# A change to a kernel

A Trainium2 kernel in raw Bass. Each change is traced through the code before it is run; then its result is given, and at the end why.

## The inputs

From the reference program:

~~~python
kernel_name = 'mk_xattn_ffn_d1_seqx_r4_7cec41'
~~~

The reference program's inputs, by name, type and shape:

~~~text
x: float32 [32, 256, 256]
ctx_1024: float32 [32, 77, 256]
mask_BxS2_bk0: bool [32, 77]
L0_xattn_ln_x_g: float32 [256]
L0_xattn_ln_x_b: float32 [256]
L0_xattn_ln_l_g: float32 [256]
L0_xattn_ln_l_b: float32 [256]
L0_xattn_q_gamma: float32 [64]
L0_xattn_k_gamma: float32 [64]
L0_xattn_W_q: float32 [256, 256]
L0_xattn_W_kv: float32 [256, 512]
L0_xattn_W_out: float32 [256, 256]
L0_xattn_b_out: float32 [256]
L0_ffn_gate_weight: float32 [8, 256]
L0_ffn_gate_bias: float32 [8]
L0_ffn_up_weights: float32 [8, 128, 256]
L0_ffn_down_weights: float32 [8, 256, 128]
L0_ffn_shared_up_weight: float32 [512, 256]
L0_ffn_shared_down_weight: float32 [256, 512]
~~~

## The kernel

This version passes the check below. Parts that the changes do not touch are left out, as marked.

~~~python
from contextlib import ExitStack
import concourse.bass as bass
from concourse import mybir
F32 = mybir.dt.float32
F32R = mybir.dt.float32r
U8 = mybir.dt.uint8
ALU = mybir.AluOpType
ACT = mybir.ActivationFunctionType
AX_X = mybir.AxisListType.X
LN_EPS = 1e-5
RMS_EPS = 1e-8
MASKED = 3.0e38
ROUTED_SCALE = 2.5
DMA = 16
def build(nc, x, ctx_in, mask, g_x, b_x, g_l, b_l, q_gamma, k_gamma, w_q, w_kv, w_out, b_out,
          gate_t, gate_bias, up_t, down_t, out):
    B, S, D = x.shape
    C = ctx_in.shape[1]
    P = 128
    DH = q_gamma.shape[0]
    H = D // DH
    T = S // P
    FT = D // P
    KEYS = S + C
    CH = 3
    KC = KEYS // CH
    KPAD = KEYS + KEYS % 2
    E = gate_t.shape[1]
    F = up_t.shape[1] // P
    FS = F - E
    PAIRS = F // 2
    SP_PAIRS = FS // 2
    U = T * H
    G = E // 4
    assert KC * CH == KEYS and KC <= P and D == 256 and S == 256 and 2 * DH == P and FS == 4
    ACC = 1 + 2 * E
    with ExitStack() as stack:
        def sb(name, shape, dt=F32):
            return stack.enter_context(nc.sbuf_tensor(name, shape, dt))
        def sem(name):
            return stack.enter_context(nc.semaphore(name))
        ident = sb("ident", [P, P])
        head_sel = sb("head_sel", [P, 2])
        lower = sb("lower", [P, E, E])
# ... lines 45 to 49 left out
        gam_qk = sb("gam_qk", [P, 1])
        bout_row = sb("bout_row", [P, D])
        gbias = sb("gbias", [P, E])
# ... lines 53 to 73 left out
        q_hi, q_lo = sb("q_hi", [P, FT, S], F32R), sb("q_lo", [P, FT, S], F32R)
        q_sq = sb("q_sq", [P, FT, S])
        q_norm = sb("q_norm", [P, U])
        q_scale = sb("q_scale", [P, U])
        k_sq = sb("k_sq", [KC, CH, D])
        k_sum = sb("k_sum", [KC, CH * H])
        k_norm = sb("k_norm", [KC, CH * H])
        k_scale = sb("k_scale", [KC, CH * H])
        k_rms = sb("k_rms", [KC, CH, D])
        v_sb = sb("v_sb", [KC, CH, D])
        k_hi, k_lo = sb("k_hi", [P, FT, KPAD], F32R), sb("k_lo", [P, FT, KPAD], F32R)
# ... lines 85 to 101 left out
        exp_neg = sb("exp_neg", [P, T, E])
        sig_den = sb("sig_den", [P, T, E])
        score = sb("score", [P, T, E])
        biased = sb("biased", [P, T, E])
        pair_hi = sb("pair_hi", [P, T * G, 2])
        pair_lo = sb("pair_lo", [P, T * G, 2])
        top1 = sb("top1", [P, T * G])
        mid_a = sb("mid_a", [P, T * G])
        mid_b = sb("mid_b", [P, T * G])
        top2 = sb("top2", [P, T * G])
        group_sum = sb("group_sum", [P, T, G])
        group_sel = sb("group_sel", [P, T, G])
        in_group = sb("in_group", [P, T, E])
        above = sb("above", [P, T, E, E])
        tied = sb("tied", [P, T, E, E])
        tied_low = sb("tied_low", [P, T, E, E])
        beats = sb("beats", [P, T, E, E])
        rank = sb("rank", [P, T, E])
        picked = sb("picked", [P, T, E])
        pick_sum = sb("pick_sum", [P, T])
        pick_eps = sb("pick_eps", [P, T])
        pick_inv = sb("pick_inv", [P, T])
        route_w = sb("route_w", [P, T, E])
# ... lines 125 to 131 left out
        attn_ps = stack.enter_context(nc.psum_tensor("attn_ps", [P, 4, 512], F32))
        up_ps = stack.enter_context(nc.psum_tensor("up_ps", [P, 2, 512], F32))
        down_ps = stack.enter_context(nc.psum_tensor("down_ps", [P, 2, 512], F32))
# ... lines 135 to 141 left out
        lnt_ps, q_ps, kv_ps, qn_ps, kt_ps = sem("lnt_ps"), sem("q_ps"), sem("kv_ps"), sem("qn_ps"), sem("kt_ps")
        score_ps, pt_ps, pv_ps = sem("score_ps"), sem("pt_ps"), sem("pv_ps")
        at_ps, out_ps, x2t_ps, logit_ps = sem("at_ps"), sem("out_ps"), sem("x2t_ps"), sem("logit_ps")
        up_done, down_done = sem("up_done"), sem("down_done")
        ln_full_done = sem("ln_full_done")
        q_hi_done, q_sq_done = sem("q_hi_done"), sem("q_sq_done")
        k_sq_done, v_done, k_hi_done = sem("k_sq_done"), sem("v_done"), sem("k_hi_done")
        prob_done, pt_done = sem("prob_done"), sem("pt_done")
        at_hi_done, x2_hi_done, exp_neg_done = sem("at_hi_done"), sem("x2_hi_done"), sem("exp_neg_done")
        relu_done, relu2_done = sem("relu_done"), sem("relu2_done")
        ln1_step, var1_done, x_hat_done, mask_done = sem("ln1_step"), sem("var1_done"), sem("x_hat_done"), sem("mask_done")
        ln_hi_done, q_lo_done, q_norm_done = sem("ln_hi_done"), sem("q_lo_done"), sem("q_norm_done")
        k_sum_done, k_norm_done, k_rms_done, k_lo_done = sem("k_sum_done"), sem("k_norm_done"), sem("k_rms_done"), sem("k_lo_done")
        masked_done, neg_max_done = sem("masked_done"), sem("neg_max_done")
        row_inv_done, attn_done, at_lo_done, x1_done = sem("row_inv_done"), sem("attn_done"), sem("at_lo_done"), sem("x1_done")
        ln2_step, var2_done, x2_hat_done, x2_lo_done = sem("ln2_step"), sem("var2_done"), sem("x2_hat_done"), sem("x2_lo_done")
# ... lines 158 to 163 stand in the diff
        block = stack.enter_context(nc.Block())
        def steps(eng, step):
# ... lines 166 to 200 left out
        def _(pe):
            def split_product(out_ap, stationary, moving, first, last):
                (s_hi, s_lo), (m_hi, m_lo) = stationary, moving
                nc.tensor.matmul(out_ap, s_hi, m_hi, start=first, stop=False)
                nc.tensor.matmul(out_ap, s_hi, m_lo, start=False, stop=False)
                return nc.tensor.matmul(out_ap, s_lo, m_hi, start=False, stop=last)
            def transpose_ln(b, first):
                pe.wait_ge(x_hat_done, b + 1)
                for ft in range(FT):
                    if not first:
                        pe.wait_ge(pt_done, b * U - (2 if ft == 0 else 1))
                    for t in range(T):
# ... lines 213 to 232 stand in the diff
                                         (w_hi[:, k, D:3 * D], w_lo[:, k, D:3 * D]), k == 0, k == FT - 1)
                last.then_inc(kv_ps, 1)
            def sum_q_squares(b, first):
                pe.wait_ge(q_sq_done, b + 1)
# ... lines 237 to 250 stand in the diff
                        last = nc.tensor.transpose(attn_ps[:, ft, c * KC:(c + 1) * KC],
                                                   k_rms[:, c, ft * P:(ft + 1) * P], ident[0:KC, 0:KC])
                    last.then_inc(kt_ps, 1)
            def scores(b, u):
# ... lines 255 to 264 left out
            def transpose_probs(b, u):
# ... lines 266 to 270 left out
                for c in range(CH):
                    last = nc.tensor.transpose(attn_ps[0:KC, (u + 2) % 3, c * P:(c + 1) * P],
                                               probs[:, u, c * KC:(c + 1) * KC], ident[:])
                last.then_inc(pt_ps, 1)
            def probs_times_v(b, u, first):
                if u == 0:
                    pe.wait_ge(q_norm_done, b + 1)
                    if not first:
                        pe.wait_ge(exp_neg_done, b)
                pe.wait_ge(pt_done, b * U + u + 1)
                h = u % H
                for c in range(CH):
                    last = nc.tensor.matmul(attn_ps[:, 3, u * DH:(u + 1) * DH],
# ... lines 284 to 286 left out
            def transpose_attn(b):
                pe.wait_ge(attn_done, b + 1)
                pe.wait_ge(pt_done, b * U + U)
                for t in range(T):
                    for ft in range(FT):
                        last = nc.tensor.transpose(attn_ps[:, 0, ft * S + t * P:ft * S + (t + 1) * P],
                                                   attn[:, t * H + 2 * ft:t * H + 2 * ft + 2, :], ident[:])
                last.then_inc(at_ps, 1)
            def project_out(b):
                pe.wait_ge(at_hi_done, b + 1)
                pe.wait_ge(at_lo_done, b + 1)
                for t in range(T):
                    for k in range(FT):
                        cols = slice(t * P, (t + 1) * P)
# ... lines 301 to 310 stand in the diff
                                                   x2_hat[:, t, ft * P:(ft + 1) * P], ident[:])
                last.then_inc(x2t_ps, 1)
            def router(b):
                pe.wait_ge(x2_hi_done, b + 1)
                pe.wait_ge(x2_lo_done, b + 1)
                for t in range(T):
                    for k in range(FT):
                        cols = slice(t * P, (t + 1) * P)
                        last = split_product(attn_ps[:, 3, t * E:(t + 1) * E], (x2_hi[:, k, cols], x2_lo[:, k, cols]),
                                             (gate_hi[:, k, :], gate_lo[:, k, :]), k == 0, k == FT - 1)
                last.then_inc(logit_ps, 1)
# ... lines 322 to 327 stand in the diff
                    for k in range(FT):
                        cols = slice((2 * p + j) * P, (2 * p + j + 1) * P)
                        last = split_product(up_ps[:, p % 2, j * S:(j + 1) * S], (up_hi[:, k, cols], up_lo[:, k, cols]),
                                             (x2_hi[:, k, :], x2_lo[:, k, :]), k == 0, k == FT - 1)
                last.then_inc(up_done, 1)
            def hidden(f, t):
                cols = slice((f % 2) * S + t * P, (f % 2) * S + (t + 1) * P)
                slot = (f // 2) % HID_RING
                return hid_hi[:, slot, cols], hid_lo[:, slot, cols]
            def down_shared(b, t, first):
                if t == 0:
                    pe.wait_ge(hid_hi_done, b * PAIRS + SP_PAIRS)
                    pe.wait_ge(hid_lo_done, b * PAIRS + SP_PAIRS)
                    if not first:
                        pe.wait_ge(acc_done, b * ACC)
                for f in range(FS):
                    last = split_product(down_ps[:, 0, t * D:(t + 1) * D], hidden(f, t),
# ... lines 345 to 352 stand in the diff
                    pe.wait_ge(acc_done, b * ACC + 2 * e - 1)
                elif not first:
                    pe.wait_ge(acc_done, b * ACC - 2)
# ... lines 356 to 359 left out
            def step(b, experts, following):
                first = isinstance(b, int) and b == 0
                f, f_first = (b - 1, isinstance(b, int) and b == 1)
                def ffn(what, n):
                    if experts:
                        if what == "up":
                            up(f, n, f_first)
                        elif what == "shared":
                            down_shared(f, n, f_first)
# ... lines 369 to 427 stand in the diff
            down_expert(B - 1, 3, False)
            up(B - 1, 5, False)
            for e in range(4, E):
                down_expert(B - 1, e, False)
        @block.scalar
        def _(act):
            def split_hi(n, dst, src):
                nc.scalar.activation(dst, src, ACT.Copy).then_inc(w_hi_done, 1)
            def ln_full(b, first):
# ... lines 437 to 444 left out
                last.then_inc(ln_full_done, 1)
            def q_out(b, first):
                act.wait_ge(q_ps, b + 1)
# ... lines 448 to 462 stand in the diff
                    act.wait_ge(kt_ps, b * FT + ft + 1)
                    if not first:
                        act.wait_ge(score_ps, b * U)
                    nc.scalar.activation(k_hi[:, ft, 0:KEYS], attn_ps[:, ft, 0:KEYS], ACT.Copy,
                                         scale=gam_qk[:]).then_inc(k_hi_done, 1)
            def softmax(b, u, first):
                act.wait_ge(neg_max_done, b * T + u // H + 1)
                if not first:
                    act.wait_ge(pt_ps, b * U - U + u + 1)
                    act.wait_ge(row_inv_done, b)
                nc.scalar.activation(probs[:, u, :], masked[:, u, :], ACT.Exp, bias=neg_max[:, u:u + 1],
                                     scale=q_scale[:, u:u + 1], accum_out=row_sum[:, u:u + 1]).then_inc(prob_done, 1)
            def pt_out(b, u, first):
                act.wait_ge(pt_ps, b * U + u + 1)
                if not first or u >= PT_RING:
                    act.wait_ge(pv_ps, b * U + u + 1 - PT_RING)
                nc.scalar.activation(probs_t[:, u % PT_RING, :], attn_ps[0:KC, (u + 2) % 3, 0:CH * P],
                                     ACT.Copy).then_inc(pt_done, 1)
            def attn_high(b, first):
# ... lines 482 to 484 left out
                nc.scalar.activation(at_hi[:], attn_ps[:, 0, :].rearrange("p (f s) -> p f s", f=FT),
                                     ACT.Copy).then_inc(at_hi_done, 1)
            def x2_high(b, first):
# ... lines 488 to 494 stand in the diff
                act.wait_ge(logit_ps, b + 1)
                if not first:
                    act.wait_ge(router_step, (b - 1) * ROUTER_STEPS + 1)
                nc.scalar.activation(exp_neg[:], attn_ps[:, 3, 0:T * E].rearrange("p (t e) -> p t e", t=T),
                                     ACT.Exp, scale=-1.0).then_inc(exp_neg_done, 1)
            def hidden(b, p, first):
                act.wait_ge(up_done, b * PAIRS + p + 1)
                nc.scalar.activation(relu_sb[:, p % 2, :], up_ps[:, p % 2, :], ACT.Relu).then_inc(relu_done, 1)
                act.wait_ge(relu_done, b * PAIRS + p + 1)
                if not first or p >= 2:
                    act.wait_ge(hid_hi_done, b * PAIRS + p - 1)
                    act.wait_ge(hid_lo_done, b * PAIRS + p - 1)
                nc.scalar.activation(relu2[:, p % 2, :], relu_sb[:, p % 2, :], ACT.Square).then_inc(relu2_done, 1)
            def step(b, experts, following):
# ... lines 509 to 550 stand in the diff
            def carry():
                nc.vector.memset(carrier[:], 0.0)
            def layer_norm1(b, first):
# ... lines 554 to 583 left out
            def ln_high(b, first):
                dve.wait_ge(ln_full_done, b + 1)
                if not first:
                    dve.wait_ge(kv_ps, b * CH)
                nc.vector.tensor_copy(ln_hi[:], ln_t[:]).then_inc(ln_hi_done, 1)
# ... lines 589 to 595 stand in the diff
                if not first:
# ... lines 597 to 627 stand in the diff
                    if not first:
                        dve.wait_ge(prob_done, b * U - U + u + 2)
# ... lines 630 to 634 left out
            def negate_max(b, t):
                cols = slice(t * H, (t + 1) * H)
                dve.wait_ge(masked_done, b * U + (t + 1) * H)
# ... lines 638 to 646 stand in the diff
                    dve.wait_ge(at_ps, b)
                nc.vector.tensor_tensor(attn[:], attn_ps[:, 3, :].rearrange("p (u d) -> p u d", d=DH),
                                        row_inv[:].unsqueeze(2).to_broadcast([P, U, DH]), ALU.mult).then_inc(attn_done, 1)
            def attn_low(b):
                dve.wait_ge(at_hi_done, b + 1)
                nc.vector.tensor_tensor(at_lo[:], attn_ps[:, 0, :].rearrange("p (f s) -> p f s", f=FT), at_hi[:],
                                        ALU.subtract).then_inc(at_lo_done, 1)
# ... lines 654 to 670 left out
            def normalize2(b, first):
# ... lines 672 to 674 left out
                for t in range(T):
                    last = nc.vector.tensor_scalar(x2_hat[:, t, :], x1[:, t, :], mv2[:, t, 0:1], rstd2[:, t:t + 1],
                                                   ALU.subtract, ALU.mult)
                last.then_inc(x2_hat_done, 1)
            def x2_low(b):
# ... lines 680 to 743 stand in the diff
                if p >= HID_RING or not first:
                    dve.wait_ge(down_done, b * (E + 1) + used)
                nc.vector.tensor_copy(hid_hi[:, p % HID_RING, :], relu2[:, p % 2, :]).then_inc(hid_hi_done, 1)
            def add_shared(b, first):
                dve.wait_ge(down_done, b * (E + 1) + 1)
                if not first:
                    dve.wait_ge(stored, b * DMA)
                nc.vector.tensor_tensor(acc[:], down_ps[:, 0, :].rearrange("p (t d) -> p t d", d=D), x1[:],
                                        ALU.add).then_inc(acc_done, 1)
# ... lines 753 to 763 left out
            def step(b, experts, following):
                first = isinstance(b, int) and b == 0
                f, f_first = b - 1, isinstance(b, int) and b == 1
                def high(p):
                    if experts:
                        hidden_high(f, p, f_first)
# ... lines 770 to 820 stand in the diff
                    last = nc.vector.memset(head_sel[h * DH:(h + 1) * DH, block_head:block_head + 1], float(h == block_head))
            last.then_inc(head_sel_done, 1)
            layer_norm1(0, True)
            dve.wait_ge(vectors_in, 10 * DMA)
            nc.vector.tensor_tensor(gam_qk[:], gam_q[:], gam_k[:], ALU.mult).then_inc(gamma_done, 1)
            normalize1(0, True)
            dve.wait_ge(w_hi_done, 1)
# ... lines 828 to 841 stand in the diff
            add_expert(f, 1)
            hidden_high(f, 4, False)
# ... lines 844 to 849 left out
        def _(pool):
            def inverse_root(dst, src, done):
                nc.gpsimd.tensor_tensor(dst, src, minus_half[0:src.shape[0], 0:src.shape[1]], ALU.pow).then_inc(done, 1)
# ... lines 853 to 860 left out
            def residual(b, first):
# ... lines 862 to 864 left out
                nc.gpsimd.tensor_tensor(x_res[:], x_in[:], bout_row[:].unsqueeze(1).to_broadcast([P, T, D]),
                                        ALU.add).then_inc(x_res_done, 1)
            def q_scales(b, first):
                pool.wait_ge(q_norm_done, b + 1)
# ... lines 869 to 879 stand in the diff
                    pool.wait_ge(x2_hat_done, b)
                inverse_root(rstd2[:], var2[:], rstd2_done)
# ... lines 882 to 885 left out
            def step(b, experts, following):
                first = isinstance(b, int) and b == 0
# ... lines 888 to 895 stand in the diff
                low(4)
                low(5)
                if following:
# ... lines 899 to 905 stand in the diff
            for h in range(2):
                rows = slice(h * DH, (h + 1) * DH)
# ... lines 908 to 922 left out
                                    pattern=[[-1, P]], channel_multiplier=1).then_inc(consts, 1)
            rstd_first(0, True)
# ... lines 925 to 931 stand in the diff
_INS = ["x", "ctx", "mask", "g_x", "b_x", "g_l", "b_l", "q_gamma", "k_gamma", "w_q", "w_kv", "w_out", "b_out",
        "gate_t", "gate_bias", "up_t", "down_t"]
# ... lines 934 to 941 left out
    up, down = np.asarray(L0_ffn_up_weights), np.asarray(L0_ffn_down_weights)
    experts, inner, dim = up.shape
# ... lines 944 to 960 left out
~~~

## The check

Each version is built for the chip and then run in the instruction-level simulator with its race detector on. The run must end, and the outputs must be finite and agree with the reference within bounds. A version can fail by a data race, a semaphore race, a deadlock, NaN or inf, wrong values, a read of memory that it has not written, or a refusal by the build. The simulator fills memory that was never written with NaN and refuses most reads of bytes that still belong to an earlier tile.

## Change 1, to the kernel above

~~~diff
--- before.py
+++ after.py
@@ -158,6 +158,7 @@
         router_step, hid_hi_done, acc_done = sem("router_step"), sem("hid_hi_done"), sem("acc_done")
         rstd1_done, ln_lo_done, x_res_done = sem("rstd1_done"), sem("ln_lo_done"), sem("x_res_done")
         q_scale_done, k_scale_done, rstd2_done, hid_lo_done = sem("q_scale_done"), sem("k_scale_done"), sem("rstd2_done"), sem("hid_lo_done")
+        PARTS = (slice(1, 3), slice(0, 1))
         LN1_STEPS = 2 * (T + 1)
         LN2_STEPS = 2 * T
         ROUTER_STEPS = 23
@@ -213,20 +214,20 @@
                         nc.tensor.transpose(attn_ps[:, 1 + ft, t * P:(t + 1) * P], x_hat[:, t, ft * P:(ft + 1) * P], ident[:])
                     nc.tensor.transpose(attn_ps[:, 1 + ft, S:KEYS], c_hat[:, ft * P:(ft + 1) * P],
                                         ident[0:C, 0:C]).then_inc(lnt_ps, 1)
-            def project_q(b):
-                pe.wait_ge(ln_hi_done, b + 1)
-                pe.wait_ge(ln_lo_done, b + 1)
+            def project_q(b, experts):
+                if experts:
+                    pe.wait_ge(acc_done, (b - 2) * ACC + ACC - 2)
                 for ft in range(FT):
                     for k in range(FT):
                         cols = slice(ft * P, (ft + 1) * P)
-                        last = split_product(attn_ps[:, 0, ft * S:(ft + 1) * S],
+                        last = split_product(down_ps[:, 1, ft * S:(ft + 1) * S],
                                              (w_hi[:, k, cols], w_lo[:, k, cols]),
                                              (ln_hi[:, k, 0:S], ln_lo[:, k, 0:S]), k == 0, k == FT - 1)
                 last.then_inc(q_ps, 1)
             def project_kv(b, c):
-                if c == 0:
-                    pe.wait_ge(q_sq_done, b + 1)
-                    pe.wait_ge(q_lo_done, b + 1)
+                if c == 1:
+                    pe.wait_ge(ln_hi_done, b + 1)
+                    pe.wait_ge(ln_lo_done, b + 1)
                 rows = slice(c * KC, (c + 1) * KC)
                 for k in range(FT):
                     last = split_product(attn_ps[0:KC, c, :], (ln_hi[:, k, rows], ln_lo[:, k, rows]),
@@ -237,14 +238,14 @@
                 if first:
                     pe.wait_ge(head_sel_done, 1)
                 if not first:
-                    pe.wait_ge(x1_done, b)
+                    pe.wait_ge(x2_lo_done, b)
                 for t in range(T):
                     for ft in range(FT):
                         last = nc.tensor.matmul(attn_ps[:, 3, t * H + 2 * ft:t * H + 2 * ft + 2],
                                                 q_sq[:, ft, t * P:(t + 1) * P], head_sel[:], start=True, stop=True)
                 last.then_inc(qn_ps, 1)
             def transpose_k(b):
-                pe.wait_ge(k_rms_done, b + 1)
+                pe.wait_ge(k_rms_done, b * CH + CH)
                 pe.wait_ge(v_done, b + 1)
                 for ft in range(FT):
                     for c in range(CH):
@@ -301,10 +302,8 @@
                         last = split_product(attn_ps[:, 3, t * D:(t + 1) * D], (at_hi[:, k, cols], at_lo[:, k, cols]),
                                              (w_hi[:, k, 3 * D:4 * D], w_lo[:, k, 3 * D:4 * D]), k == 0, k == FT - 1)
                 last.then_inc(out_ps, 1)
-            def transpose_x2(b, following):
+            def transpose_x2(b):
                 pe.wait_ge(x2_hat_done, b + 1)
-                if following:
-                    pe.wait_ge(q_norm_done, b + 2)
                 for t in range(T):
                     for ft in range(FT):
                         last = nc.tensor.transpose(attn_ps[:, 3, ft * S + t * P:ft * S + (t + 1) * P],
@@ -322,6 +321,9 @@
             def up(b, p, first):
                 if first and p == 0:
                     pe.wait_ge(w_lo_done, 3)
+                if p == 0:
+                    pe.wait_ge(x2_hi_done, b + 1)
+                    pe.wait_ge(x2_lo_done, b + 1)
                 if p >= 2 or not first:
                     pe.wait_ge(relu_done, b * PAIRS + p - 1)
                 for j in range(2):
@@ -345,8 +347,11 @@
                                          (down_hi[:, f, :], down_lo[:, f, :]), f == 0, f == FS - 1)
                 if t == T - 1:
                     last.then_inc(down_done, 1)
-            def down_expert(b, e, first):
+            def down_expert(b, e, first, following=True):
                 f = FS + e
+                if e == 0 and following:
+                    pe.wait_ge(q_sq_done, b + 2)
+                    pe.wait_ge(q_lo_done, b + 2)
                 pe.wait_ge(hid_hi_done, b * PAIRS + f // 2 + 1)
                 pe.wait_ge(hid_lo_done, b * PAIRS + f // 2 + 1)
                 if e > 0:
@@ -369,59 +374,74 @@
                         else:
                             down_expert(f, n, f_first)
                 ffn("up", 0)
+                sum_q_squares(b, first)
+                if experts:
+                    router(f)
+                transpose_k(b)
                 ffn("up", 1)
-                transpose_k(b)
                 ffn("up", 2)
-                scores(b, 0)
-                scores(b, 1)
+                for u in range(4):
+                    scores(b, u)
                 ffn("shared", 0)
-                scores(b, 2)
-                scores(b, 3)
-                ffn("shared", 1)
                 scores(b, 4)
                 scores(b, 5)
-                ffn("up", 3)
+                ffn("shared", 1)
                 scores(b, 6)
                 scores(b, 7)
+                ffn("up", 3)
+                transpose_probs(b, 0)
                 ffn("down", 0)
-                fill = [("down", 1), ("up", 4), ("down", 2), ("down", 3), ("up", 5), ("down", 4), None, ("down", 5)]
-                for u in range(U):
-                    transpose_probs(b, u)
-                    if fill[u]:
-                        ffn(*fill[u])
-                    if u:
-                        probs_times_v(b, u - 1, first)
-                probs_times_v(b, U - 1, first)
+                transpose_probs(b, 1)
+                probs_times_v(b, 0, first)
+                ffn("down", 1)
+                transpose_probs(b, 2)
+                probs_times_v(b, 1, first)
+                ffn("up", 4)
+                transpose_probs(b, 3)
+                probs_times_v(b, 2, first)
+                ffn("down", 2)
+                transpose_probs(b, 4)
+                probs_times_v(b, 3, first)
+                ffn("up", 5)
+                transpose_probs(b, 5)
+                probs_times_v(b, 4, first)
+                ffn("down", 3)
+                transpose_probs(b, 6)
+                probs_times_v(b, 5, first)
+                ffn("down", 4)
+                transpose_probs(b, 7)
+                probs_times_v(b, 6, first)
                 if following:
                     transpose_ln(b + 1, False)
+                probs_times_v(b, 7, first)
+                ffn("down", 5)
+                transpose_attn(b)
                 ffn("down", 6)
-                transpose_attn(b)
                 ffn("down", 7)
                 project_out(b)
                 if following:
-                    project_q(b + 1)
                     project_kv(b + 1, 1)
-                    sum_q_squares(b + 1, False)
                     project_kv(b + 1, 2)
-                transpose_x2(b, following)
-                if following:
                     project_kv(b + 1, 0)
-                router(b)
+                transpose_x2(b)
+                if following:
+                    project_q(b + 1, experts)
             pe.wait_ge(consts, 1)
             transpose_ln(0, True)
             pe.wait_ge(w_lo_done, 1)
-            project_q(0)
             project_kv(0, 1)
-            sum_q_squares(0, True)
             project_kv(0, 2)
             project_kv(0, 0)
+            project_q(0, False)
             steps(pe, step)
-            for p in range(3):
-                up(B - 1, p, False)
+            up(B - 1, 0, False)
+            router(B - 1)
+            up(B - 1, 1, False)
+            up(B - 1, 2, False)
             for t in range(T):
                 down_shared(B - 1, t, False)
             up(B - 1, 3, False)
-            down_expert(B - 1, 0, False)
+            down_expert(B - 1, 0, False, False)
             down_expert(B - 1, 1, False)
             up(B - 1, 4, False)
             down_expert(B - 1, 2, False)
@@ -448,15 +468,18 @@
                 if not first:
                     act.wait_ge(score_ps, b * U)
                     act.wait_ge(qn_ps, b)
-                qv = attn_ps[:, 0, :].rearrange("p (f s) -> p f s", f=FT)
+                qv = down_ps[:, 1, :].rearrange("p (f s) -> p f s", f=FT)
                 nc.scalar.activation(q_hi[:], qv, ACT.Copy).then_inc(q_hi_done, 1)
                 nc.scalar.activation(q_sq[:], qv, ACT.Square).then_inc(q_sq_done, 1)
-            def kv_out(b, first):
-                act.wait_ge(kv_ps, b * CH + CH)
-                if not first:
-                    act.wait_ge(k_sum_done, b)
+            def k_squares(b, part, first):
+                act.wait_ge(kv_ps, b * CH + 2 + part)
+                if not first:
+                    act.wait_ge(k_sum_done, b * 2)
+                nc.scalar.activation(k_sq[:, PARTS[part], :], attn_ps[0:KC, PARTS[part], 0:D],
+                                     ACT.Square).then_inc(k_sq_done, 1)
+            def v_out(b, first):
+                if not first:
                     act.wait_ge(pv_ps, b * U)
-                nc.scalar.activation(k_sq[:], attn_ps[0:KC, 0:CH, 0:D], ACT.Square).then_inc(k_sq_done, 1)
                 nc.scalar.activation(v_sb[:], attn_ps[0:KC, 0:CH, D:2 * D], ACT.Copy).then_inc(v_done, 1)
             def k_high(b, first):
                 for ft in range(FT):
@@ -488,7 +511,6 @@
                 act.wait_ge(x2t_ps, b + 1)
                 if not first:
                     act.wait_ge(up_done, b * PAIRS)
-                    act.wait_ge(logit_ps, b)
                 nc.scalar.activation(x2_hi[:], attn_ps[:, 3, :].rearrange("p (f s) -> p f s", f=FT),
                                      ACT.Copy).then_inc(x2_hi_done, 1)
             def router_exp(b, first):
@@ -509,42 +531,57 @@
                 first = isinstance(b, int) and b == 0
                 f, f_first = b - 1, isinstance(b, int) and b == 1
                 ffn = (lambda p: hidden(f, p, f_first)) if experts else (lambda p: None)
-                kv_out(b, first)
                 if first:
                     act.wait_ge(up_in, DMA)
                     split_hi(1, up_hi[:], up_stage[:])
+                ffn(0)
+                if experts:
+                    router_exp(f, f_first)
+                k_high(b, first)
+                if first:
                     act.wait_ge(down_in, DMA)
                     split_hi(2, down_hi[:], down_stage[:])
-                ffn(0)
                 ffn(1)
-                k_high(b, first)
                 ffn(2)
                 for u in range(4):
                     softmax(b, u, first)
+                softmax(b, 4, first)
                 ffn(3)
-                for u in range(4, U):
-                    softmax(b, u, first)
-                for u in range(U):
+                pt_out(b, 0, first)
+                softmax(b, 5, first)
+                pt_out(b, 1, first)
+                softmax(b, 6, first)
+                softmax(b, 7, first)
+                pt_out(b, 2, first)
+                ffn(4)
+                pt_out(b, 3, first)
+                pt_out(b, 4, first)
+                ffn(5)
+                for u in range(5, U):
                     pt_out(b, u, first)
-                    if u == 2:
-                        ffn(4)
-                    if u == 5:
-                        ffn(5)
                 if following:
                     ln_full(b + 1, False)
                 attn_high(b, first)
                 if following:
+                    k_squares(b + 1, 0, False)
+                    k_squares(b + 1, 1, False)
+                x2_high(b, first)
+                if following:
+                    v_out(b + 1, False)
                     q_out(b + 1, False)
-                x2_high(b, first)
-                router_exp(b, first)
             act.wait_ge(weights_in, 4 * DMA)
             nc.scalar.activation(gate_hi[:], gate_stage[:], ACT.Copy)
             split_hi(0, w_hi[:], w_stage[:])
             act.wait_ge(vectors_in, 10 * DMA)
             ln_full(0, True)
+            k_squares(0, 0, True)
+            k_squares(0, 1, True)
+            v_out(0, True)
             q_out(0, True)
             steps(act, step)
-            for p in range(PAIRS):
+            hidden(B - 1, 0, False)
+            router_exp(B - 1, False)
+            for p in range(1, PAIRS):
                 hidden(B - 1, p, False)
         @block.vector
         def _(dve):
@@ -589,7 +626,7 @@
             def q_low(b):
                 dve.wait_ge(q_hi_done, b + 1)
                 dve.wait_ge(q_sq_done, b + 1)
-                nc.vector.tensor_tensor(q_lo[:], attn_ps[:, 0, :].rearrange("p (f s) -> p f s", f=FT), q_hi[:],
+                nc.vector.tensor_tensor(q_lo[:], down_ps[:, 1, :].rearrange("p (f s) -> p f s", f=FT), q_hi[:],
                                         ALU.subtract).then_inc(q_lo_done, 1)
             def q_norms(b, first):
                 dve.wait_ge(qn_ps, b + 1)
@@ -597,31 +634,32 @@
                     dve.wait_ge(q_scale_done, b)
                 nc.vector.tensor_scalar(q_norm[:], attn_ps[:, 3, 0:U], DH * RMS_EPS * RMS_EPS, None,
                                         ALU.max).then_inc(q_norm_done, 1)
-            def k_norms(b, first):
-                dve.wait_ge(k_sq_done, b + 1)
-                nc.vector.tensor_reduce(k_sum[:], k_sq[:].rearrange("p c (h d) -> p (c h) d", d=DH), AX_X,
+            def k_norms(b, part, first):
+                cs = PARTS[part]
+                cols = slice(cs.start * H, cs.stop * H)
+                dve.wait_ge(k_sq_done, b * 2 + part + 1)
+                nc.vector.tensor_reduce(k_sum[:, cols], k_sq[:, cs, :].rearrange("p c (h d) -> p (c h) d", d=DH), AX_X,
                                         ALU.add).then_inc(k_sum_done, 1)
-                dve.wait_ge(k_sum_done, b + 1)
-                if not first:
-                    dve.wait_ge(k_scale_done, b)
-                nc.vector.tensor_scalar(k_norm[:], k_sum[:], 1.0 / DH, RMS_EPS * RMS_EPS, ALU.mult,
+                dve.wait_ge(k_sum_done, b * 2 + part + 1)
+                if not first:
+                    dve.wait_ge(k_scale_done, b * 2)
+                nc.vector.tensor_scalar(k_norm[:, cols], k_sum[:, cols], 1.0 / DH, RMS_EPS * RMS_EPS, ALU.mult,
                                         ALU.max).then_inc(k_norm_done, 1)
-            def k_normalize(b, first):
-                dve.wait_ge(k_scale_done, b + 1)
+            def k_normalize(b, part, first):
+                dve.wait_ge(k_scale_done, b * 2 + part + 1)
                 dve.wait_ge(v_done, b + 1)
                 if not first:
                     dve.wait_ge(kt_ps, b * FT)
-                for c in range(CH):
-                    last = nc.vector.tensor_tensor(
+                for c in range(PARTS[part].start, PARTS[part].stop):
+                    nc.vector.tensor_tensor(
                         k_rms[:, c, :].rearrange("p (h d) -> p h d", d=DH),
                         attn_ps[0:KC, c, 0:D].rearrange("p (h d) -> p h d", d=DH),
-                        k_scale[:, c * H:(c + 1) * H].unsqueeze(2).to_broadcast([KC, H, DH]), ALU.mult)
-                last.then_inc(k_rms_done, 1)
-            def k_low(b):
-                for ft in range(FT):
-                    dve.wait_ge(k_hi_done, b * FT + ft + 1)
-                    nc.vector.scalar_tensor_tensor(k_lo[:, ft, 0:KEYS], attn_ps[:, ft, 0:KEYS], gam_qk[:],
-                                                   k_hi[:, ft, 0:KEYS], ALU.mult, ALU.subtract).then_inc(k_lo_done, 1)
+                        k_scale[:, c * H:(c + 1) * H].unsqueeze(2).to_broadcast([KC, H, DH]),
+                        ALU.mult).then_inc(k_rms_done, 1)
+            def k_low(b, ft):
+                dve.wait_ge(k_hi_done, b * FT + ft + 1)
+                nc.vector.scalar_tensor_tensor(k_lo[:, ft, 0:KEYS], attn_ps[:, ft, 0:KEYS], gam_qk[:],
+                                               k_hi[:, ft, 0:KEYS], ALU.mult, ALU.subtract).then_inc(k_lo_done, 1)
             def mask_scores(b, u, first):
                 if u % 2 == 0:
                     dve.wait_ge(score_ps, b * U + u + 2)
@@ -638,9 +676,10 @@
                 dve.wait_ge(q_scale_done, b + 1)
                 nc.vector.scalar_tensor_tensor(neg_max[:, cols], row_max[:, cols], -1.0, q_scale[:, cols],
                                                ALU.mult, ALU.mult).then_inc(neg_max_done, 1)
-            def attn_out(b, first):
+            def invert_sums(b):
                 dve.wait_ge(prob_done, b * U + U)
                 nc.vector.reciprocal(row_inv[:], row_sum[:]).then_inc(row_inv_done, 1)
+            def attn_out(b, first):
                 dve.wait_ge(row_inv_done, b + 1)
                 dve.wait_ge(pv_ps, b * U + U)
                 if not first:
@@ -680,64 +719,70 @@
                 dve.wait_ge(x2_hi_done, b + 1)
                 nc.vector.tensor_tensor(x2_lo[:], attn_ps[:, 3, :].rearrange("p (f s) -> p f s", f=FT), x2_hi[:],
                                         ALU.subtract).then_inc(x2_lo_done, 1)
-            def route(b):
-                k = b * ROUTER_STEPS
-                n = [0]
-                def then(ins, needs=None):
-                    n[0] += 1
-                    ins.then_inc(router_step, 1)
-                def after(count):
-                    dve.wait_ge(router_step, k + count)
-                dve.wait_ge(exp_neg_done, b + 1)
-                then(nc.vector.tensor_scalar(sig_den[:], exp_neg[:], 1.0, None, ALU.add))
-                after(1)
-                then(nc.vector.reciprocal(score[:], sig_den[:]))
-                after(2)
-                then(nc.vector.tensor_tensor(biased[:], score[:], gbias[:].unsqueeze(1).to_broadcast([P, T, E]), ALU.add))
-                after(3)
+            def route(b, *levels):
+                for level in levels:
+                    route_level(b, level)
+            def route_level(b, level):
+                upto = (0, 1, 2, 3, 5, 8, 9, 10, 12, 13, 15, 16, 17, 18, 19, 20, 21, 22, 23)
                 quad = biased[:].rearrange("p t (g a c) -> p (t g) a c", a=2, c=2)
-                then(nc.vector.tensor_tensor(pair_hi[:], quad[:, :, :, 0], quad[:, :, :, 1], ALU.max))
-                then(nc.vector.tensor_tensor(pair_lo[:], quad[:, :, :, 0], quad[:, :, :, 1], ALU.min))
-                after(5)
-                then(nc.vector.tensor_tensor(top1[:], pair_hi[:, :, 0], pair_hi[:, :, 1], ALU.max))
-                then(nc.vector.tensor_tensor(mid_a[:], pair_hi[:, :, 0], pair_hi[:, :, 1], ALU.min))
-                then(nc.vector.tensor_tensor(mid_b[:], pair_lo[:, :, 0], pair_lo[:, :, 1], ALU.max))
-                after(8)
-                then(nc.vector.tensor_tensor(top2[:], mid_a[:], mid_b[:], ALU.max))
-                after(9)
-                then(nc.vector.tensor_tensor(group_sum[:].rearrange("p t g -> p (t g)"), top1[:], top2[:], ALU.add))
-                after(10)
-                then(nc.vector.tensor_tensor(group_sel[:, :, 0], group_sum[:, :, 0], group_sum[:, :, 1], ALU.is_ge))
-                then(nc.vector.tensor_tensor(group_sel[:, :, 1], group_sum[:, :, 0], group_sum[:, :, 1], ALU.is_lt))
-                after(12)
-                then(nc.vector.tensor_tensor(in_group[:].rearrange("p t (g q) -> p (t g) q", g=G),
-                                             biased[:].rearrange("p t (g q) -> p (t g) q", g=G),
-                                             group_sel[:].rearrange("p t g -> p (t g)").unsqueeze(2).to_broadcast([P, T * G, E // G]),
-                                             ALU.mult))
-                after(13)
                 other = in_group[:].unsqueeze(2).to_broadcast([P, T, E, E])
                 own = in_group[:].unsqueeze(3).to_broadcast([P, T, E, E])
-                then(nc.vector.tensor_tensor(above[:], other, own, ALU.is_gt))
-                then(nc.vector.tensor_tensor(tied[:], other, own, ALU.is_equal))
-                after(15)
-                then(nc.vector.tensor_tensor(tied_low[:], tied[:], lower[:].unsqueeze(1).to_broadcast([P, T, E, E]), ALU.mult))
-                after(16)
-                then(nc.vector.tensor_tensor(beats[:], above[:], tied_low[:], ALU.add))
-                after(17)
-                then(nc.vector.tensor_reduce(rank[:], beats[:], AX_X, ALU.add))
-                after(18)
-                then(nc.vector.scalar_tensor_tensor(picked[:], rank[:], 2.0, score[:], ALU.is_lt, ALU.mult))
-                after(19)
-                then(nc.vector.tensor_reduce(pick_sum[:], picked[:], AX_X, ALU.add))
-                after(20)
-                then(nc.vector.tensor_scalar(pick_eps[:], pick_sum[:], 1e-20, None, ALU.add))
-                after(21)
-                then(nc.vector.reciprocal(pick_inv[:], pick_eps[:]))
-                after(22)
-                then(nc.vector.scalar_tensor_tensor(route_w[:], picked[:], ROUTED_SCALE,
-                                                    pick_inv[:].unsqueeze(2).to_broadcast([P, T, E]),
-                                                    ALU.mult, ALU.mult))
-                assert n[0] == ROUTER_STEPS
+                if level == 1:
+                    dve.wait_ge(exp_neg_done, b + 1)
+                else:
+                    dve.wait_ge(router_step, b * ROUTER_STEPS + upto[level - 1])
+                if level == 1:
+                    nc.vector.tensor_scalar(sig_den[:], exp_neg[:], 1.0, None, ALU.add).then_inc(router_step, 1)
+                elif level == 2:
+                    nc.vector.reciprocal(score[:], sig_den[:]).then_inc(router_step, 1)
+                elif level == 3:
+                    nc.vector.tensor_tensor(biased[:], score[:], gbias[:].unsqueeze(1).to_broadcast([P, T, E]),
+                                            ALU.add).then_inc(router_step, 1)
+                elif level == 4:
+                    nc.vector.tensor_tensor(pair_hi[:], quad[:, :, :, 0], quad[:, :, :, 1], ALU.max).then_inc(router_step, 1)
+                    nc.vector.tensor_tensor(pair_lo[:], quad[:, :, :, 0], quad[:, :, :, 1], ALU.min).then_inc(router_step, 1)
+                elif level == 5:
+                    nc.vector.tensor_tensor(top1[:], pair_hi[:, :, 0], pair_hi[:, :, 1], ALU.max).then_inc(router_step, 1)
+                    nc.vector.tensor_tensor(mid_a[:], pair_hi[:, :, 0], pair_hi[:, :, 1], ALU.min).then_inc(router_step, 1)
+                    nc.vector.tensor_tensor(mid_b[:], pair_lo[:, :, 0], pair_lo[:, :, 1], ALU.max).then_inc(router_step, 1)
+                elif level == 6:
+                    nc.vector.tensor_tensor(top2[:], mid_a[:], mid_b[:], ALU.max).then_inc(router_step, 1)
+                elif level == 7:
+                    nc.vector.tensor_tensor(group_sum[:].rearrange("p t g -> p (t g)"), top1[:], top2[:],
+                                            ALU.add).then_inc(router_step, 1)
+                elif level == 8:
+                    nc.vector.tensor_tensor(group_sel[:, :, 0], group_sum[:, :, 0], group_sum[:, :, 1],
+                                            ALU.is_ge).then_inc(router_step, 1)
+                    nc.vector.tensor_tensor(group_sel[:, :, 1], group_sum[:, :, 0], group_sum[:, :, 1],
+                                            ALU.is_lt).then_inc(router_step, 1)
+                elif level == 9:
+                    nc.vector.tensor_tensor(in_group[:].rearrange("p t (g q) -> p (t g) q", g=G),
+                                            biased[:].rearrange("p t (g q) -> p (t g) q", g=G),
+                                            group_sel[:].rearrange("p t g -> p (t g)").unsqueeze(2)
+                                            .to_broadcast([P, T * G, E // G]), ALU.mult).then_inc(router_step, 1)
+                elif level == 10:
+                    nc.vector.tensor_tensor(above[:], other, own, ALU.is_gt).then_inc(router_step, 1)
+                    nc.vector.tensor_tensor(tied[:], other, own, ALU.is_equal).then_inc(router_step, 1)
+                elif level == 11:
+                    nc.vector.tensor_tensor(tied_low[:], tied[:], lower[:].unsqueeze(1).to_broadcast([P, T, E, E]),
+                                            ALU.mult).then_inc(router_step, 1)
+                elif level == 12:
+                    nc.vector.tensor_tensor(beats[:], above[:], tied_low[:], ALU.add).then_inc(router_step, 1)
+                elif level == 13:
+                    nc.vector.tensor_reduce(rank[:], beats[:], AX_X, ALU.add).then_inc(router_step, 1)
+                elif level == 14:
+                    nc.vector.scalar_tensor_tensor(picked[:], rank[:], 2.0, score[:], ALU.is_lt,
+                                                   ALU.mult).then_inc(router_step, 1)
+                elif level == 15:
+                    nc.vector.tensor_reduce(pick_sum[:], picked[:], AX_X, ALU.add).then_inc(router_step, 1)
+                elif level == 16:
+                    nc.vector.tensor_scalar(pick_eps[:], pick_sum[:], 1e-20, None, ALU.add).then_inc(router_step, 1)
+                elif level == 17:
+                    nc.vector.reciprocal(pick_inv[:], pick_eps[:]).then_inc(router_step, 1)
+                elif level == 18:
+                    nc.vector.scalar_tensor_tensor(route_w[:], picked[:], ROUTED_SCALE,
+                                                   pick_inv[:].unsqueeze(2).to_broadcast([P, T, E]),
+                                                   ALU.mult, ALU.mult).then_inc(router_step, 1)
             def hidden_high(b, p, first):
                 dve.wait_ge(relu2_done, b * PAIRS + p + 1)
                 used = {0: -4, 1: -2, 2: 0, 3: 1, 4: 1, 5: 3}[p]
@@ -770,51 +815,74 @@
                 def add(e):
                     if experts:
                         add_expert(f, e)
-                k_norms(b, first)
-                if experts:
-                    route(f)
-                k_normalize(b, first)
+                def routing(*levels):
+                    if experts:
+                        route(f, *levels)
+                k_normalize(b, 0, first)
+                q_low(b)
+                k_normalize(b, 1, first)
                 high(0)
-                high(1)
-                k_low(b)
-                high(2)
-                for u in range(4):
-                    mask_scores(b, u, first)
-                negate_max(b, 0)
-                if experts:
-                    add_shared(f, f_first)
-                for u in range(4, U):
-                    mask_scores(b, u, first)
-                negate_max(b, 1)
+                q_norms(b, first)
+                routing(1)
+                k_low(b, 0)
+                routing(2)
+                k_low(b, 1)
+                routing(3)
                 if first:
                     dve.wait_ge(w_hi_done, 2)
                     split_lo(up_lo[:], up_stage[:], up_hi[:])
                     dve.wait_ge(w_hi_done, 3)
                     split_lo(down_lo[:], down_stage[:], down_hi[:])
+                high(1)
+                routing(4)
+                high(2)
+                routing(5)
+                mask_scores(b, 0, first)
+                mask_scores(b, 1, first)
+                routing(6)
+                mask_scores(b, 2, first)
+                mask_scores(b, 3, first)
+                routing(7)
+                negate_max(b, 0)
+                routing(8, 9, 10)
+                mask_scores(b, 4, first)
+                mask_scores(b, 5, first)
+                routing(11, 12)
+                if experts:
+                    add_shared(f, f_first)
+                routing(13)
+                mask_scores(b, 6, first)
+                mask_scores(b, 7, first)
+                routing(14)
+                negate_max(b, 1)
+                routing(15, 16)
+                if following:
+                    layer_norm1(b + 1, False)
+                routing(17)
                 high(3)
+                routing(18)
                 add(0)
                 if following:
-                    layer_norm1(b + 1, False)
+                    normalize1(b + 1, False)
                 add(1)
                 high(4)
                 add(2)
-                if following:
-                    normalize1(b + 1, False)
+                high(5)
                 add(3)
-                high(5)
+                invert_sums(b)
                 add(4)
+                attn_out(b, first)
                 add(5)
-                attn_out(b, first)
                 if following:
                     ln_high(b + 1, False)
+                attn_low(b)
                 add(6)
-                attn_low(b)
+                layer_norm2(b, first)
                 add(7)
-                layer_norm2(b, first)
-                if following:
-                    q_low(b + 1)
-                    q_norms(b + 1, False)
                 normalize2(b, first)
+                if following:
+                    k_norms(b + 1, 0, False)
+                    k_norms(b + 1, 1, False)
                 x2_low(b)
             for h in range(2):
                 for block_head in range(2):
@@ -828,14 +896,16 @@
             nc.vector.tensor_tensor(gate_lo[:], gate_stage[:], gate_hi[:], ALU.subtract)
             split_lo(w_lo[:], w_stage[:], w_hi[:])
             ln_high(0, True)
-            q_low(0)
-            q_norms(0, True)
+            k_norms(0, 0, True)
+            k_norms(0, 1, True)
             dve.wait_ge(gamma_done, 1)
             steps(dve, step)
             f = B - 1
-            route(f)
-            for p in range(3):
-                hidden_high(f, p, False)
+            hidden_high(f, 0, False)
+            route(f, *range(1, 10))
+            hidden_high(f, 1, False)
+            route(f, *range(10, 19))
+            hidden_high(f, 2, False)
             add_shared(f, False)
             hidden_high(f, 3, False)
             add_expert(f, 0)
@@ -869,11 +939,12 @@
                 if not first:
                     pool.wait_ge(prob_done, b * U)
                 inverse_root(q_scale[:], q_norm[:], q_scale_done)
-            def k_scales(b, first):
-                pool.wait_ge(k_norm_done, b + 1)
-                if not first:
-                    pool.wait_ge(k_rms_done, b)
-                inverse_root(k_scale[:], k_norm[:], k_scale_done)
+            def k_scales(b, part, first):
+                cols = slice(PARTS[part].start * H, PARTS[part].stop * H)
+                pool.wait_ge(k_norm_done, b * 2 + part + 1)
+                if not first:
+                    pool.wait_ge(k_rms_done, b * CH)
+                inverse_root(k_scale[:, cols], k_norm[:, cols], k_scale_done)
             def rstd_second(b, first):
                 pool.wait_ge(var2_done, b + 1)
                 if not first:
@@ -888,8 +959,9 @@
                 def low(p):
                     if experts:
                         hidden_low(b - 1, p)
-                k_scales(b, first)
-                for p in range(4):
+                low(0)
+                q_scales(b, first)
+                for p in range(1, 4):
                     low(p)
                 if following:
                     rstd_first(b + 1, False)
@@ -899,7 +971,8 @@
                     ln_low(b + 1)
                 rstd_second(b, first)
                 if following:
-                    q_scales(b + 1, False)
+                    k_scales(b + 1, 0, False)
+                    k_scales(b + 1, 1, False)
                     residual(b + 1, False)
             for dst, src in ((ln_g[:, 0, :], g_l), (ln_g[:, 1, :], g_x), (ln_b[:, 0, :], b_l), (ln_b[:, 1, :], b_x)):
                 pool.dma_start(dst, src).then_inc(vectors_in, DMA)
@@ -925,7 +998,8 @@
             pool.wait_ge(vectors_in, 10 * DMA)
             residual(0, True)
             ln_low(0)
-            q_scales(0, True)
+            k_scales(0, 0, True)
+            k_scales(0, 1, True)
             steps(pool, step)
             for p in range(PAIRS):
                 hidden_low(B - 1, p)
~~~

### Trace

1. Hunks, in order.
   - `PARTS` splits the key chunks into (1,2) and (0).
   - `project_q` moves from `attn_ps` bank 0 to `down_ps` bank 1, and its waits change.
   - `project_kv` takes the ln waits at c == 1 and loses `q_sq_done`/`q_lo_done`.
   - `sum_q_squares` waits on `x2_lo_done`. `transpose_k` waits on three `k_rms_done` per batch.
   - `transpose_x2` loses `q_norm_done`. `up` gains the x2 waits at p == 0. `down_expert` e == 0 gains the q waits.
   - PE step is reordered: `sum_q_squares(b)` and `router(f)` now stand at the start of step b.
   - ACT splits `kv_out`, reads q from `down_ps` and drops `logit_ps` in `x2_high`. Its step is reordered.
   - DVE splits `k_norms`, `k_normalize`, `k_low`, `attn_out` and `route`. Its step is reordered.
   - Pool splits `k_scales` and moves `q_scales` into the step.

2. Sizes. D=256, DH=64, H=4, T=2 and FT=2, so U=8. The slicing by quads, `group_sel[:, :, 0]` and `[:, :, 1]`, and the fill list of experts 0 to 7 give E=8, F=12, PAIRS=6, ACC=17.

3. Prologue. PE issues kv 1, 2, 0, then q. `kv_ps` reaches 1, 2, 3. `k_squares` part 0 waits for 2 (chunks 1 and 2 written) and part 1 for 3. `k_sq_done` reaches 2, and `k_norms` waits for 1 and 2. `k_scales` waits for `k_norm_done` 1 and 2. The column ranges are 4:12 and 0:4, together all 12. Every `k_scale` column has a writer.

4. `transpose_k(0)` overwrites banks 0 and 1. It waits for `k_rms_done` 3 (one increment for each chunk) and `v_done` 1. `k_squares` precedes `v_out` on ACT, whose queue is FIFO, and its results also feed k_rms. Those readers are closed.

5. Does `scores` still have q_lo, now that `project_kv` no longer waits for it? Lines 255 to 264 are left out. `q_low(b)` precedes `k_low(b, ...)` on DVE, so a wait on `k_lo_done` there would cover it. Nothing is concluded about the unseen wait.

6. Reuse of `down_ps` bank 1. In step 1, `down_expert(0, 0)` waits for `q_sq_done` ≥ 2 and `q_lo_done` ≥ 2, which cover the readers of q(1). `project_q(2, True)` waits for `acc_done` ≥ 0*17+15 = 15. `add_shared` gives 1 and experts 0 to 6 give 14, hence 15. The exact bank choice in `down_expert` is left out. Alternation from expert 0 in bank 1 would put expert 6 there too, so the count fits.

7. Removed `logit_ps` wait in `x2_high`. The router of batch b-1 reads x2_hi. In step b PE issues `router(f)` before up 5, and `up_done` ≥ b*6 comes from that later matmul. MATMULs complete in program order on TensorE, as the Trainium skill's page "TensorE: Matmul & The Clock Gate" says, so this wait covers the router.

8. Bank 3 of `attn_ps`, at the start of step b with experts on. PE order is `ffn("up", 0)`, `sum_q_squares(b, first)`, `router(f)`, `transpose_k(b)`. Take b=1, f=0.
   - `sum_q_squares(1)` writes `attn_ps[:, 3, t * H + 2 * ft:t * H + 2 * ft + 2]`: t=0 gives columns 0:2 and 2:4, t=1 gives 4:6 and 6:8. The last matmul raises `qn_ps` to 2.
   - `router(0)` writes `attn_ps[:, 3, t * E:(t + 1) * E]`: columns 0:8 and then 8:16. Its first matmul has `start` true.
   - The reader is `q_norms(1)` on DVE: it waits for `qn_ps` ≥ 2 and reads `attn_ps[:, 3, 0:U]`, columns 0:8.

   The router's t=0 output covers exactly the eight columns that `q_norms` has yet to read.

9. Is there a line that holds the router until the read is over? Its whole wait list is `pe.wait_ge(x2_hi_done, b + 1)` and `pe.wait_ge(x2_lo_done, b + 1)`, with b=0. `up(0, 0)` has already waited on both at ≥ 1, so they pass at once. No `q_norm_done` wait lies between the two functions. The old one, `pe.wait_ge(q_norm_done, b + 2)`, stood in `transpose_x2` and is removed. The remaining one is `pe.wait_ge(q_norm_done, b + 1)` in `probs_times_v` u == 0, long after the router. `x2_lo_done` ≥ 1 comes from step 0, before `q_norms(1)` exists on DVE, so it gives no indirect order.

10. Could DVE be early enough anyway? It needs `qn_ps` 2, raised by the matmul directly in front of the router. DVE must also pass `k_normalize(1, 0)`, `q_low(1)`, `k_normalize(1, 1)` and `high(0)` first. `high(0)` waits for `relu2_done`, which ACT produces from up(0, 0). PE meanwhile issues the router's twelve matmuls. The read and the overwriting matmul are unordered, and the write will normally land first. The Trainium skill's PSUM page also makes TensorE writing and VectorE reading one bank and quadrant together a collision, whatever the columns.

11. Correction to the scope of step 8: with b=0 `experts` is off, no router follows, and `q_norms(0)` is safe. The fault starts at b=1 and repeats in each step with experts. The epilogue's `router(B - 1)` has no fresh `sum_q_squares` in front of it.

12. Is there a deadlock ahead of that?
    - Step 0: PE waits on q_sq, then k_rms and v. DVE goes k_normalize, q_low, q_norms, k_low with no PE product beyond q, kv, qn and kt.
    - `negate_max(0, 0)` needs `q_scale_done`, and Pool runs `q_scales(0)` first in its step.
    - The softmax of u=4 needs masks 4 to 7, and PE issues scores 0 to 7 before `transpose_probs(0)`.
    - At the tail, `transpose_ln(1)` needs x_hat of batch 1, produced by `normalize1` before `invert_sums`. Its `pt_done` waits are 6 and 7, reached without pv 7 unless a left-out wait differs.
    - `k_norms(1, ...)` on DVE waits for ACT squares, which need kv. PE issues kv after `project_out` without needing x2_low.

    No cycle shows in the printed lines.

13. Router levels. `upto` gives 0, 1, 2, 3, 5, 8, 9, 10, 12, 13, 15 and then by ones from 15 to 23. The increments for each level are 1,1,1,2,3,1,1,2,1,2,1 and then seven of 1, total 23 = ROUTER_STEPS. `routing(1)` follows `q_norms` on DVE, so the fault does not deadlock it.

14. Weighing. The unordered pair in `attn_ps` bank 3, columns 0:8, exists on every schedule from step 1: the router's t=0 matmuls against the `q_norms(1)` read. Wrong query norms would follow, but the race detector should meet the overlapping accesses first. The forecast is a data race.

Verdict before the run: it fails with a data race (chance of passing: 3 in 100).

### Result

The version failed with a data race.

~~~text
PsumBankConflict: PSUM bank conflict (core 0): DVE READ(attn_ps) and the earlier PE WRITE(attn_ps) both use PSUM bank 3, partitions 0-31, and nothing orders them: the earlier instruction is PE instruction #202 and engine DVE is only synchronized with PE instructions through #190.
Prior Instruction I-380 :  PE Matmult out=[dt.float32@attn_ps_set+1544:[[2048, 128], [1, 8]]] in=[dt.float32r@gate_hi_set+8:[[16, 128], [1, 8]], dt.float32r@x2_lo_set+384:[[512, 128], [1, 128]]] start_tensor_calc=False stop_tensor_calc=True tile_size=(128, 128) tile_position=(0, 0)  update:S[logit_ps]++1
Current Instruction I-2460 : DVE TensorScalarPtr wait:S[q_scale_done]>=1 out=[dt.float32@q_norm_set:[[8, 128], [1, 8]]] in=[dt.float32@attn_ps_set+1536:[[2048, 128], [1, 8]], 0.000000000000006400000000000001] op0=AluOpType.max reverse0=False op1=AluOpType.bypass reverse1=False apply_transpose=False is_tensor_scalar_addr=False is_scalar_tensor_tensor=False is_tensor_tensor_scan=False negate_second_output=False  update:S[q_norm_done]++1
~~~

## Trying a fix

Steps 8 and 9 already found it. The DVE read at `attn_ps_set+1536` is `q_norms(1)`. PE #202 is the last of `router(0)`'s twelve matmuls, at +1544 (columns 8:16), and #190 ends `sum_q_squares(1)`. The router lacks a `q_norm_done` wait at `b + 1`.

~~~diff
--- before.py
+++ after.py
@@ -377,4 +377,5 @@
                 sum_q_squares(b, first)
                 if experts:
+                    pe.wait_ge(q_norm_done, b + 1)
                     router(f)
                 transpose_k(b)
~~~

In step 1 the wait is for 2, the increment of the `q_norms(1)` read, so every router write to bank 3 follows it. The main risk is a deadlock: DVE reaches `q_norms(b)` through `q_low(b)`, both `k_normalize` parts and `high(0)`. These need the earlier `project_q`, `project_kv` and `up(f, 0)`, none needs the router, and ACT issues `hidden(f, 0)` before `router_exp`. A second fault in left-out lines remains possible. Chance of passing: 86 in 100.

The patched version passed the check.

The pass confirms that ordering `router(f)` after the `q_norms(b)` read closes the reported conflict and that the new wait does not deadlock; the patched version was not run on a chip. It cures the fault and keeps every hunk of the change. It gives up the freedom of the router, and of `transpose_k(b)` behind it in PE's queue, to start before that read. No hunk was tested alone.

## Why change 1 failed

Deciding rule, from the message and the Trainium skill's PSUM page: accesses by two engines to one bank and quadrant must be ordered, even at different columns. Before the change, `pe.wait_ge(q_norm_done, b + 2)` in `transpose_x2`, which preceded `router`, protected the bank. A chip can be harmed (not run): overlap in time raises `PSUM_COLLISION` with wrong data, and the router's t=0 output also overwrites the unread norms in columns 0:8.

The trace in hindsight. The forecast was right. Steps 8 and 9 decided it: the router follows the square sums in one bank, and its wait list holds no `q_norm_done`. Step 10 counted the twelve matmuls and cited the collision regardless of columns. Step 14 is false in "the race detector should meet the overlapping accesses first": the reported write covers columns 8:16, disjoint from the read, and is called a bank conflict. The t=0 overwrite that it names belongs to the same fault, and the same wait orders it in the patched version. Step 5 left the wait in `scores` open, step 6 assumed the expert bank alternation, and step 12 rested partly on left-out waits. The failing run does not settle those; the patched version's pass shows no deadlock and no reported race there, but not what the left-out lines say.

To carry over. When PE work is reordered so that two producers write one PSUM bank and quadrant back to back, check that the second producer is ordered, directly or through other waits, after the first one's reader on another engine, and look for that wait among the removed lines, even if the columns differ.
